# A change to a kernel

A Trainium2 kernel in raw Bass. Each change is traced through the code before it is run; then its result is given, and at the end why.

## The inputs

From the reference program:

~~~python
kernel_name = 'mk_cond_resid_d1_seqx_r2_3a38c0'
_drawn_inputs = setup_inputs
def setup_inputs(seed: int=0):
    np.random.seed(seed)
    _w = jnp.asarray
    def _rec_inputs():
        import jax
        import jax.numpy as jnp
        _rk = jax.random.key(seed)
        x = -0.0003929 + 0.9999 * jax.random.normal(jax.random.fold_in(_rk, 1), (8, 1024, 512), jnp.float32)
        _lenS = 1024 - jax.random.randint(jax.random.fold_in(_rk, 7), (8,), 0, max(1, 1024 // 4) + 1, jnp.int32)
        _lenS2 = 1024 - jax.random.randint(jax.random.fold_in(_rk, 8), (8,), 0, max(1, 1024 // 4) + 1, jnp.int32)
        itok_BxS_2_50255 = jax.random.randint(jax.random.fold_in(_rk, 11), (8, 1024), 2, 25128, jnp.int32)
        cond_1024 = -0.00920427 + 1.00102 * jax.random.normal(jax.random.fold_in(_rk, 12), (8, 512), jnp.float32)
        return (x, itok_BxS_2_50255, cond_1024)
    x, itok_BxS_2_50255, cond_1024 = _rec_inputs()
    def _L0_cond_setup():
        import jax, jax.numpy as jnp
        import numpy as np
        HASH_PRIME = 5099
        MIN_CAPACITY = 4
        key = jax.random.key(seed)
        ks = jax.random.split(key, 8)
        B, T, D, F, E = (8, 1024, 512, 1024, 16)
        return {'x': jax.random.normal(ks[0], (B, T, D), dtype=jnp.float32), 'token_ids': jax.random.randint(ks[1], (B, T), 0, 50257, dtype=jnp.int32), 'shift_state': jax.random.normal(ks[2], (B, D), dtype=jnp.float32), 'time_maa_k': jax.random.uniform(ks[3], (D,), dtype=jnp.float32), 'time_maa_r': jax.random.uniform(ks[4], (D,), dtype=jnp.float32), 'w_recept': jax.random.normal(ks[5], (D, D), dtype=jnp.float32) * 0.02, 'w_key': jax.random.normal(ks[6], (E, D, F), dtype=jnp.float32) * 0.02, 'w_value': jax.random.normal(ks[7], (E, F, D), dtype=jnp.float32) * 0.02}
    _L0_cond_all = _L0_cond_setup()
    _L0_cond_in = {k: v for k, v in _L0_cond_all.items() if k in ('time_maa_k', 'time_maa_r', 'w_recept', 'w_key', 'w_value')}
    del _L0_cond_all
    return {'x': x, 'itok_BxS_2_50255': itok_BxS_2_50255, 'cond_1024': cond_1024, 'L0_cond_time_maa_k': _L0_cond_in['time_maa_k'], 'L0_cond_time_maa_r': _L0_cond_in['time_maa_r'], 'L0_cond_w_recept': _L0_cond_in['w_recept'], 'L0_cond_w_key': _L0_cond_in['w_key'], 'L0_cond_w_value': _L0_cond_in['w_value']}
def setup_inputs(seed=0):
    import zlib
    import numpy as np
    out = dict(_drawn_inputs(seed))
    spreads = {}
    factors = {'cond_1024': 8.0, 'L0_cond_time_maa_r': 8.0, 'L0_cond_w_recept': 6.101}
    for name, (base, spread) in spreads.items():
        noise = np.random.default_rng([zlib.crc32(name.encode()), seed]).standard_normal(out[name].shape)
        drawn = base * np.exp(spread * noise) if base else spread * noise
        out[name] = jnp.asarray(drawn.astype(out[name].dtype))
    for name, factor in factors.items():
        out[name] = (out[name] * factor).astype(out[name].dtype)
    return out
~~~

## The kernel

This version passes the check below. Parts that the changes do not touch are left out, as marked.

~~~python
import math
from contextlib import ExitStack
import concourse.bass as bass
from concourse import mybir
F32 = mybir.dt.float32
F32R = mybir.dt.float32r
BF16 = mybir.dt.bfloat16
I32 = mybir.dt.int32
ALU = mybir.AluOpType
ACT = mybir.ActivationFunctionType
AX_X = mybir.AxisListType.X
HASH_PRIME = 5099
P = 128
RAW_SLOTS = 3
H_SLOTS = 3
# ... lines 16 to 22 stand in the diff
    N = B * T
    C = N // E
    J = N // P
    ST = C // P
    A = N // P
    G = N // C
    Q = P // BLOCK
# ... lines 30 to 36 stand in the diff
    assert DQ == KD * BLOCK
    unhash = pow(HASH_PRIME, -1, E)
# ... lines 39 to 47 stand in the diff
    SIG_AFTER = [(KD + 1, KD + 2, KD + 3, KD + 3)] + [
        tuple(g * KD + a for a in (KD + 2, KD + 2, KD + 3, KD + 3)) for g in range(1, G)]
    FIRST_XK = (60, 61, 62, 63)
    FIRST_KEY = (46, 49, 52, 55)
    TAIL = ((0, D // 2), (D // 2, D))
    with ExitStack() as ctx:
        def sb(name, shape, dt):
            return ctx.enter_context(nc.sbuf_tensor(name, shape, dt))
        def psum(name):
# ... lines 57 to 63 stand in the diff
        sigmoid_table = sb("sigmoid_table", [P, 1], F32)
# ... lines 65 to 70 stand in the diff
        with ExitStack() as phase1:
            def p1(name, shape, dt=F32):
                phase1_words.append(math.prod(shape[1:]))
                return phase1.enter_context(nc.sbuf_tensor(name, shape, dt))
            xT = p1("xT", [P, X_SLOTS, KD, 1 + C])
            wr_raw = p1("wr_raw", [P, KD, D])
            wr_hi = p1("wr_hi", [P, KD, D], F32R)
            wr_lo = p1("wr_lo", [P, KD, D], F32R)
            mix = p1("mix", [P, MIX_SLOTS, C])
            xr_hi = p1("xr_hi", [P, 2, KD, C], F32R)
            xr_lo = p1("xr_lo", [P, 2, KD, C], F32R)
        pair_odd = sb("pair_odd", [P, SB, 2 * DQ], F32)
        wv_hi = sb("wv_hi", [P, KF, D], F32R)
        wv_lo = sb("wv_lo", [P, KF, D], F32R)
        hid = sb("hid", [P, H_SLOTS, C], F32)
        h_hi = sb("h_hi", [P, KF, C], F32R)
        h_lo = sb("h_lo", [P, KF, C], F32R)
        sb("phase1_rest", [P, sum(phase1_words) - 4 * KF * C - H_SLOTS * C - SB * 2 * DQ], F32)
# ... lines 89 to 96 stand in the diff
            prod = rt("prod", [P, E, J])
            tri = rt("tri", [P, P], BF16)
# ... lines 99 to 130 stand in the diff
        wk_lo = sb("wk_lo", [P, KD, F], F32R)
        xrow = sb("xrow", [P, ST, D], F32)
        pair_even = sb("pair_even", [P, SB, 2 * DQ], F32)
        prev_t = sb("prev_t", [P, 2, C], F32)
        cur_t = sb("cur_t", [P, 2, C], F32)
        xk_hi = sb("xk_hi", [P, KD, C], F32R)
        xk_lo = sb("xk_lo", [P, KD, C], F32R)
        pair = [pair_even, pair_odd]
        acc = [psum(f"acc{i}") for i in range(BANKS)]
# ... lines 140 to 147 stand in the diff
            return acc[(G * ST + e * (KF + ST) + m) % BANKS]
        def down_bank(e, t):
            return up_bank(e, KF + t)
        s_ids = sem("s_ids")
        s_maak = sem("s_maak")
        s_wrec = [sem(f"s_wrec{k}") for k in range(KD)]
        s_mix_left = sem("s_mix_left")
        s_maar = sem("s_maar")
        s_x_left = sem("s_x_left")
        s_zeros = sem("s_zeros")
        s_keep = sem("s_keep")
        s_left = sem("s_left")
        s_hi_left = sem("s_hi_left")
        s_lo_left = sem("s_lo_left")
        s_term = sem("s_term")
        s_raw = [sem(f"s_raw{i}") for i in range(RAW_SLOTS)]
        s_x = [[sem(f"s_x{b}{k}") for k in range(KD)] for b in range(X_SLOTS)]
        s_store = [sem(f"s_store{t}") for t in range(ST)]
        s_cur = [sem(f"s_cur{t}") for t in range(ST)]
        s_pair = [sem(f"s_pair{b}") for b in range(2)]
# ... lines 168 to 185 stand in the diff
        s_hi_right = sem("s_hi_right")
        s_mix = sem("s_mix")
        s_rhi = sem("s_rhi")
        s_rlo = sem("s_rlo")
        s_R = sem("s_R")
        s_sig = sem("s_sig")
        s_whi = sem("s_whi")
        s_wlo = sem("s_wlo")
        s_block = sem("s_block")
        s_xdiff = sem("s_xdiff")
        s_xk = sem("s_xk")
        s_xhi = sem("s_xhi")
        s_xlo = sem("s_xlo")
        s_U = sem("s_U")
        s_relu = sem("s_relu")
        s_sq = sem("s_sq")
        s_hhi = sem("s_hhi")
# ... lines 203 to 208 left out
        def _(sp):
            def load_group(g, k):
                if g >= X_SLOTS:
                    sp.wait_ge(s_mix, KD * (g - X_SLOTS) + k + 1)
                first = g * C + g // GB
                rows = slice(k * P, (k + 1) * P)
                if g == 0 and k == 0:
                    sp.dma_start(xT[:, 0, 0, 1 + HALF:1 + C], xs_t[rows, 1 + HALF:1 + C]).then_inc(
                        s_x[0][0], 16)
                else:
                    sp.dma_start(xT[:, g % X_SLOTS, k, :],
                                 xs_t[rows, first:first + 1 + C]).then_inc(s_x[g % X_SLOTS][k], 16)
            def store_gates(g):
                for t in range(ST):
                    sp.wait_ge(s_sig, g * ST + t + 1)
                    sp.dma_start(gates[g * C + t * P:g * C + (t + 1) * P, :],
# ... lines 225 to 227 left out
            def load_weight(n):
                e, c = divmod(n, NCH)
                if n >= RAW_SLOTS:
                    sp.wait_ge(s_wlo, n - RAW_SLOTS + 1)
                slot = raw[:, n % RAW_SLOTS, :]
                if c < KD:
                    sp.dma_start(slot, key[e, c]).then_inc(s_raw[n % RAW_SLOTS], 16)
                else:
                    sp.dma_start(slot.rearrange("p (i d) -> p i d", i=FPC),
                                 value[e, c - KD]).then_inc(s_raw[n % RAW_SLOTS], 16)
            def load_w_recept(k):
                sp.dma_start(wr_raw[:, k, :], w_recept_t[k * P:(k + 1) * P, :]).then_inc(s_wrec[k], 16)
            sp.dma_start(xT[:, 0, 0, 0:1 + HALF], xs_t[0:P, 0:1 + HALF]).then_inc(s_x_left, 16)
            load_w_recept(0)
            load_group(0, 0)
            for k in range(1, KD):
                load_group(0, k)
                load_w_recept(k)
            for k in range(KD):
                load_group(1, k)
            sp.dma_start(id_i, ids.rearrange("b (q j) -> (b q) j", j=J)).then_inc(s_ids, 16)
            sp.dma_start(maak[:, :], maa_k[:, :]).then_inc(s_maak, 16)
            for k in range(KD):
                load_group(2, k)
            for g in range(G):
                if g == 3:
                    for n in range(RAW_SLOTS):
                        load_weight(n)
                if g + X_SLOTS < G:
                    for k in range(KD):
                        load_group(g + X_SLOTS, k)
                for c in range(KD):
# ... lines 260 to 265 stand in the diff
                sp.wait_ge(s_scat[t], 16 * E)
            sp.wait_ge(s_scat[ST - 1], 16 * (E - 1 + len(TAIL)))
# ... lines 268 to 278 stand in the diff
            pool.tensor_copy(xr_hi[:, 0, 0, 0:HALF], mix[:, 0, 0:HALF]).then_inc(s_hi_left, 1)
# ... lines 280 to 304 stand in the diff
                                        bass.IndirectOffsetOnAxis(rows[:, a:a + 1], 0)).then_inc(s, 16)
            def gather_cur(e, t):
                if e > 0:
                    pool.wait_ge(s_scat[t], 16 * e)
                gather(x, e, t, row_tok, xrow[:, t, :], s_cur[t])
            def gather_gate(e, t):
                if e > 0:
                    pool.wait_ge(s_res, (e - 1) * ST + t + 1)
                gather(gates, e, t, row_tok, gate[:, t, :], s_gat[t])
            def gather_pairs(e):
                if e >= 2:
                    pool.wait_ge(s_block, 2 * KD * (e - 1))
                for i in range(SB):
                    a = e * SB + i
                    pool.indirect_dma_start(pair[e % 2][:, i, :], None, pairs,
                                            bass.IndirectOffsetOnAxis(row_pair[:, a:a + 1], 0)).then_inc(
                                                s_pair[e % 2], 16)
            def scatter(e, t):
                a = e * ST + t
                pool.wait_ge(s_res, e * ST + t + 1)
                pool.indirect_dma_start(out, bass.IndirectOffsetOnAxis(row_tok[:, a:a + 1], 0),
                                        xrow[:, t, :], None).then_inc(s_scat[t], 16)
            def scatter_tail(part):
                lo, hi = TAIL[part]
                t = ST - 1
                a = E * ST - 1
                pool.wait_ge(s_res, E * ST + part)
# ... lines 332 to 339 stand in the diff
            gather_pairs(1)
            for t in range(ST):
                pool.wait_ge(s_store[t], 16 * G)
            for t in range(ST):
                gather_gate(0, t)
            for e in range(E):
                if e + 2 < E:
                    gather_pairs(e + 2)
                for t in range(ST):
                    if e + 1 == E and t + 1 == ST:
                        for part in range(len(TAIL)):
                            scatter_tail(part)
                        continue
                    scatter(e, t)
                    if e + 1 < E:
                        gather_gate(e + 1, t)
                        if t > 0:
# ... lines 357 to 366 left out
        def _(act):
            def term(n):
                g, k = divmod(n, KD)
# ... lines 370 to 372 left out
                    act.wait_ge(s_keep, 1)
                if n >= MIX_SLOTS:
                    act.wait_ge(s_rlo, n - MIX_SLOTS + 1)
                act.activation(mix[:, n % MIX_SLOTS, first:C], xT[:, g % X_SLOTS, k, 1 + first:1 + C],
                               ACT.Copy, scale=keep_r[:, k:k + 1]).then_inc(s_term, 1)
            def split_xr(n):
                g, k = divmod(n, KD)
                act.wait_ge(s_mix, n + 1)
                if g >= 2:
                    act.wait_ge(s_R, ST * (g - 1))
                act.copy(xr_hi[:, g % 2, k, :], mix[:, n % MIX_SLOTS, :]).then_inc(s_rhi, 1)
            def sigmoid(g, t):
                act.wait_ge(s_R, g * ST + t + 1)
                if g > 0:
                    act.wait_ge(s_store[t], 16 * g)
                act.activation(gate[:, t, :], receptance_bank(g, t)[:, :], ACT.Sigmoid).then_inc(s_sig, 1)
            def split_weight(n):
# ... lines 390 to 396 stand in the diff
                    act.wait_ge(s_D, ST * e)
                act.copy(weight_dst(n, wk_hi, wv_hi), raw[:, n % RAW_SLOTS, :]).then_inc(s_whi, 1)
            def split_xk(e, k):
                act.wait_ge(s_xk, e * KD + k + 1)
                if e > 0:
                    act.wait_ge(s_U, KF * e)
                act.copy(xk_hi[:, k, :], prev_t[:, k % 2, :]).then_inc(s_xhi, 1)
            def relu(n):
                act.wait_ge(s_U, n + 1)
                if n >= H_SLOTS:
                    act.wait_ge(s_hlo, n - H_SLOTS + 1)
                act.activation(hid[:, n % H_SLOTS, :], up_bank(*divmod(n, KF))[:, :], ACT.Relu).then_inc(s_relu, 1)
            def split_hidden(n):
                act.wait_ge(s_sq, n + 1)
                act.copy(h_hi[:, n % KF, :], hid[:, n % H_SLOTS, :]).then_inc(s_hhi, 1)
            def split_w_recept(k):
                act.wait_ge(s_wrec[k], 16)
# ... lines 414 to 448 left out
                        split_weight(e * NCH + KD + m)
                split_hidden(n)
                if e + 1 < E:
                    w = (e + 1) * NCH
                    for k in range(KD):
                        split_weight(w + k)
                        split_xk(e + 1, k)
        @block.vector
        def _(dve):
            steps = [0]
            v = {name: t[:, :] for name, t in wide.items()}
            def step(ins, read_next=True):
                steps[0] += 1
                ins.then_inc(s_route, 1)
                if read_next:
                    dve.wait_ge(s_route, steps[0])
            def over_j(w):
# ... lines 466 to 512 stand in the diff
                step(dve.tensor_tensor_scan(v["drop_cum"], v["ones_j"], v["drop"], 0.0, ALU.mult,
                                            ALU.add))
                dve.tensor_copy(drop_total[:, :], v["drop_cum"][:, J - 1:J]).then_inc(s_drops, 1)
                step(dve.tensor_scalar(v["keep"], v["within"], float(C), None, ALU.is_lt), False)
                yield
                dve.wait_ge(s_count, 2)
                step(dve.tensor_scalar(v["drop_rank"], v["drop_cum"], drop_ps[:, 0:1], -1.0,
# ... lines 520 to 578 stand in the diff
                before, here = xT[:, 0, 0, 0:HALF], xT[:, 0, 0, 1:1 + HALF]
                factor = maar[:, 0:1]
                dve.wait_ge(s_x_left, 16)
                dve.tensor_tensor(slot, before, here, ALU.subtract).then_inc(s_left, 1)
                dve.wait_ge(s_left, 1)
                dve.wait_ge(s_maar, 16)
                dve.scalar_tensor_tensor(slot, slot, factor, here, ALU.mult, ALU.add).then_inc(s_mix_left, 1)
            def split_left():
                dve.wait_ge(s_hi_left, 1)
                dve.tensor_tensor(xr_lo[:, 0, 0, 0:HALF], mix[:, 0, 0:HALF],
                                  xr_hi[:, 0, 0, 0:HALF].bitcast(F32), ALU.subtract).then_inc(s_lo_left, 1)
            def mix_xr(n):
                g, k = divmod(n, KD)
                first = HALF if n == 0 else 0
                slot = mix[:, n % MIX_SLOTS, first:C]
                dve.wait_ge(s_term, n + 1)
                dve.scalar_tensor_tensor(slot, xT[:, g % X_SLOTS, k, first:C], maar[:, k:k + 1],
                                         slot, ALU.mult, ALU.add).then_inc(s_mix, 1)
            def split_xr(n):
                g, k = divmod(n, KD)
# ... lines 599 to 603 left out
                dve.tensor_tensor(xr_lo[:, g % 2, k, first:C], mix[:, n % MIX_SLOTS, first:C],
                                  xr_hi[:, g % 2, k, first:C].bitcast(F32),
                                  ALU.subtract).then_inc(s_rlo, 1)
            def split_weight(n):
                dve.wait_ge(s_whi, n + 1)
                dve.tensor_tensor(weight_dst(n, wk_lo, wv_lo), raw[:, n % RAW_SLOTS, :],
                                  weight_dst(n, wk_hi, wv_hi).bitcast(F32), ALU.subtract).then_inc(s_wlo, 1)
            def mix_xk(e, c):
# ... lines 612 to 617 left out
                for half, dst in enumerate((prev, cur)):
                    first = half * DQ + c * BLOCK
                    dve.transpose(dst.rearrange("p (s r) -> p s r", r=BLOCK),
                                  pair[e % 2][:, :, first:first + BLOCK]).then_inc(s_block, 1)
                dve.wait_ge(s_block, 2 * n + 2)
                dve.tensor_tensor(prev, prev, cur, ALU.subtract).then_inc(s_xdiff, 1)
                dve.wait_ge(s_xdiff, n + 1)
                dve.scalar_tensor_tensor(prev, prev, maak[:, c:c + 1], cur,
                                         ALU.mult, ALU.add).then_inc(s_xk, 1)
            def split_xk(e, k):
                dve.wait_ge(s_xhi, e * KD + k + 1)
                dve.tensor_tensor(xk_lo[:, k, :], prev_t[:, k % 2, :], xk_hi[:, k, :].bitcast(F32),
                                  ALU.subtract).then_inc(s_xlo, 1)
            def square(n):
                dve.wait_ge(s_relu, n + 1)
                h = hid[:, n % H_SLOTS, :]
                dve.tensor_tensor(h, h, h, ALU.mult).then_inc(s_sq, 1)
            def split_hidden(n):
                dve.wait_ge(s_hhi, n + 1)
                dve.tensor_tensor(h_lo[:, n % KF, :], hid[:, n % H_SLOTS, :],
                                  h_hi[:, n % KF, :].bitcast(F32), ALU.subtract).then_inc(s_hlo, 1)
            def result(e, t):
# ... lines 640 to 643 left out
                dve.scalar_tensor_tensor(gate[:, t, :], down_bank(e, t)[:, :], mask[:, n:n + 1], gate[:, t, :],
                                         ALU.mult, ALU.mult).then_inc(s_y, 1)
                dve.wait_ge(s_y, n + 1)
                dve.tensor_tensor(xrow[:, t, :], gate[:, t, :], xrow[:, t, :], ALU.add).then_inc(s_res, 1)
            def split_w_recept(k):
                dve.wait_ge(s_wrhi, k + 1)
                dve.tensor_tensor(wr_lo[:, k, :], wr_raw[:, k, :], wr_hi[:, k, :].bitcast(F32),
                                  ALU.subtract).then_inc(s_wrlo, 1)
            def result_tail(part):
                lo, hi = TAIL[part]
                t = ST - 1
                n = E * ST - 1
                bank = down_bank(E - 1, t + part)
                dve.wait_ge(s_D, n + 1 + part)
                if part == 0:
                    dve.wait_ge(s_gat[t], 16 * E)
                    dve.wait_ge(s_cur[t], 16 * E)
                dve.scalar_tensor_tensor(gate[:, t, lo:hi], bank[:, 0:hi - lo], mask[:, n:n + 1],
                                         gate[:, t, lo:hi], ALU.mult, ALU.mult).then_inc(s_y, 1)
                dve.wait_ge(s_y, n + 1 + part)
                dve.tensor_tensor(xrow[:, t, lo:hi], gate[:, t, lo:hi], xrow[:, t, lo:hi],
# ... lines 665 to 670 stand in the diff
            mix_xr(0)
            mix_xr(1)
            split_xr(0)
            for n in range(1, 2 * KD):
                if n > 1:
                    mix_xr(n)
# ... lines 677 to 682 stand in the diff
                if n + 1 < G * KD:
                    mix_xr(n + 1)
                if n < G * KD:
                    split_xr(n)
                if r in FIRST_KEY:
                    split_weight(FIRST_KEY.index(r))
                if r in DVE_ROUTE:
                    next(route)
                if r == FIRST_XK[0]:
                    dve.wait_ge(s_maak, 16)
                    mix_xk(0, 0)
                    mix_xk(0, 1)
                elif r == FIRST_XK[1]:
                    split_xk(0, 0)
                    mix_xk(0, 2)
                elif r == FIRST_XK[2]:
                    split_xk(0, 1)
# ... lines 700 to 703 left out
            for e in range(E):
# ... lines 705 to 714 left out
                if e + 1 == E:
                    for t in range(ST - 1):
                        result(e, t)
                    for part in range(len(TAIL)):
                        result_tail(part)
# ... lines 720 to 736 left out
        def _(pe):
# ... lines 738 to 741 left out
            def warm():
                pe.wait_ge(s_zeros, 1)
                for i in range(WARM):
                    pe.matmul(rt_bank[:, :], zeros[:, 0:P], zeros[:, P:P + C], start=True, stop=True)
# ... lines 746 to 771 left out
            def receptance(g, k):
                pe.wait_ge(s_rlo, g * KD + k + 1)
                if g == 0:
                    pe.wait_ge(s_wrlo, k + 1)
                for t in range(ST):
                    if k == 0 and g * ST + t >= BANKS:
                        pe.wait_ge(s_sig, g * ST + t - BANKS + 1)
                    rows = slice(t * P, (t + 1) * P)
                    mm = triple(receptance_bank(g, t)[:, :], xr_hi[:, g % 2, k, rows], xr_lo[:, g % 2, k, rows],
                                wr_hi[:, k, :], wr_lo[:, k, :], k == 0, k == KD - 1)
                    if k == KD - 1:
                        mm.then_inc(s_R, 1)
            def count():
                pe.wait_ge(s_totals, 1)
                pe.matmul(count_ps[:, 0:E], tri[:, :], totals[:, :], start=True, stop=True)
                pe.matmul(count_ps[:, E:2 * E], ones[:, :], totals[:, :], start=True,
                          stop=True).then_inc(s_count, 1)
            def count_drops():
# ... lines 790 to 810 stand in the diff
                    pe.wait_ge(s_relu, e * KF + 1)
                elif e == 0:
                    pe.wait_ge(s_sig, G * ST + m - BANKS + 1)
                elif m < BANKS - ST:
                    pe.wait_ge(s_relu, (e - 1) * KF + KF + ST - BANKS + m + 1)
                else:
                    pe.wait_ge(s_y, (e - 1) * ST + m - (BANKS - ST) + 1)
                cols = slice(m * P, (m + 1) * P)
                for k in range(KD):
                    if m == 0:
                        pe.wait_ge(s_wlo, e * NCH + k + 1)
                        pe.wait_ge(s_xlo, e * KD + k + 1)
                    mm = triple(up_bank(e, m)[:, :], wk_hi[:, k, cols], wk_lo[:, k, cols], xk_hi[:, k, :],
                                xk_lo[:, k, :], k == 0, k == KD - 1)
                mm.then_inc(s_U, 1)
            def down(e, t):
                pe.wait_ge(s_relu, e * KF + KF + t - BANKS + 1)
                rows = slice(t * P, (t + 1) * P)
                for k in range(KF):
# ... lines 830 to 833 left out
                    mm = triple(down_bank(e, t)[:, :], h_hi[:, k, rows], h_lo[:, k, rows], wv_hi[:, k, :], wv_lo[:, k, :],
                                k == 0, k == KF - 1)
                mm.then_inc(s_D, 1)
            def down_tail(part):
                lo, hi = TAIL[part]
                t = ST - 1
                bank = down_bank(E - 1, t + part)
                pe.wait_ge(s_relu, (E - 1) * KF + KF + t + part - BANKS + 1)
                rows = slice(t * P, (t + 1) * P)
                for k in range(KF):
                    mm = triple(bank[:, 0:hi - lo], h_hi[:, k, rows], h_lo[:, k, rows],
                                wv_hi[:, k, lo:hi], wv_lo[:, k, lo:hi], k == 0, k == KF - 1)
                mm.then_inc(s_D, 1)
            warm()
            for g in range(G):
                for k in range(KD):
                    if g == 0 and k == 0:
                        receptance_left()
                    elif g == 0 and k < KD - 1:
# ... lines 853 to 860 stand in the diff
                for m in range(KF):
                    up(e, m)
                for t in range(ST):
                    if e + 1 == E and t + 1 == ST:
                        for part in range(len(TAIL)):
                            down_tail(part)
                    else:
                        down(e, t)
def kernel(**inputs):
    import numpy as _np
    import concourse.bacc as _bacc
    from concourse import mybir as _mybir
    from concourse.bass_utils import run_bass_kernel_spmd as _run
    x = _np.asarray(inputs["x"])
    cond = _np.asarray(inputs["cond_1024"])
    w_key = _np.asarray(inputs["L0_cond_w_key"])
    B, T, D = x.shape
    E, _, F = w_key.shape
    xs = _np.concatenate([cond[:, None, :], x], axis=1)
    q, c, r = P // BLOCK, D // P, BLOCK
# ... lines 881 to 896 left out
    args = [nc.dram_tensor(name, a.shape, _mybir.dt.from_np(a.dtype), kind="ExternalInput").ap()
            for name, a in arrays.items()]
    out = nc.dram_tensor("out", (B * T, D), _mybir.dt.float32, kind="ExternalOutput").ap()
    gates = nc.dram_tensor("gates", (B * T, D), _mybir.dt.float32, kind="Internal").ap()
# ... lines 901 to 903 left out
~~~

## The check

Each version is built for the chip and then run in the instruction-level simulator with its race detector on. The run must end, and the outputs must be finite and agree with the reference within bounds. A version can fail by a data race, a semaphore race, a deadlock, NaN or inf, wrong values, a read of memory that it has not written, or a refusal by the build. The simulator fills memory that was never written with NaN and refuses most reads of bytes that still belong to an earlier tile.

## Change 1, to the kernel above

~~~diff
--- before.py
+++ after.py
@@ -16,7 +16,6 @@
 X_SLOTS = 3
 BLOCK = 32
 MIX_SLOTS = 5
-JB = 2
 def moe_token_shift(nc, x, pairs, xs_t, ids, maa_k, maa_r, w_recept_t, w_key, w_value, out, gates):
     B, T = ids.shape
     E, D, F = w_key.shape
@@ -30,7 +29,7 @@
     DQ = D // Q
     SB = C // BLOCK
     GB = T // C
-    JG = J // JB
+    SLOT_BLOCKS = N // BLOCK
     KD, KF = D // P, F // P
     assert E & (E - 1) == 0 and E * C == N and T & (T - 1) == 0 and T % J == 0 and T % C == 0
     assert D == 512 and F == 2 * D and ST == KD == Q == 4 and KF == 8 and G == 16
@@ -39,9 +38,10 @@
     CHUNK = F
     FPC = CHUNK // D
     NCH = KD + KF // FPC
-    N_CONST = 8
-    PE_COUNT, PE_DROP, PE_INVERT, PE_SPREAD = 12, 22, 41, 44
-    DVE_ROUTE = (6, 8, 14, 16, 18, 19, 24, 25, 26, 28, 29, 30, 32, 33, 34, 36, 37, 42, 45)
+    N_CONST = 5
+    PE_COUNT, PE_DROP = 7, 11
+    DVE_ROUTE = (0, 4, 6, 9, 11, 12)
+    ROWS_AFTER = 10
     HALF = C // 2
     WARM = 8
     BANKS = 7
@@ -57,7 +57,6 @@
             return ctx.enter_context(nc.psum_tensor(name, [P, 512], F32))
         def sem(name):
             return ctx.enter_context(nc.semaphore(name))
-        ident = sb("ident", [P, P], F32)
         maar = sb("maar", [P, KD], F32)
         keep_r = sb("keep_r", [P, KD], F32)
         maak = sb("maak", [P, KD], F32)
@@ -65,6 +64,11 @@
         mask = sb("mask", [P, A], F32)
         row_tok = sb("row_tok", [P, A], I32)
         row_pair = sb("row_pair", [P, E * SB], I32)
+        tok_id = sb("tok_id", [P, J], F32)
+        place = sb("place", [P, J], I32)
+        tok_rows = sb("tok_rows", [P, SLOT_BLOCKS], F32)
+        quarter = sb("quarter", [P, 1], F32)
+        tok_of_place = nc.dram_tensor("tok_of_place", (N, 1), F32, kind="Internal").ap()
         raw = sb("raw", [P, RAW_SLOTS, CHUNK], F32)
         gate = sb("gate", [P, ST, D], F32)
         phase1_words = []
@@ -89,8 +93,6 @@
         with ExitStack() as routing:
             def rt(name, shape, dt=F32):
                 return routing.enter_context(nc.sbuf_tensor(name, shape, dt))
-            residue = rt("residue", [P, E], I32)
-            residue_b = rt("residue_b", [P, E], BF16)
             segment = rt("segment", [P, E, J], BF16)
             onehot = rt("onehot", [P, E, J], BF16)
             cum = rt("cum", [P, E, J])
@@ -99,32 +101,18 @@
             ones = rt("ones", [P, P], BF16)
             totals = rt("totals", [P, E], BF16)
             drop_total = rt("drop_total", [P, 1], BF16)
-            index_b = rt("index_b", [P, P, JB], BF16)
-            index_j = rt("index_j", [P, J], BF16)
-            oh_b = rt("oh_b", [P, JG, P, JB], BF16)
-            oh_a = rt("oh_a", [P, JG, A, JB], BF16)
-            oh_aw = rt("oh_aw", [P, JG, 2, A, JB], BF16)
-            b_b = rt("b_b", [P, J], BF16)
-            a_b = rt("a_b", [P, J], BF16)
             wide = {name: rt(name, [P, J], dt) for name, dt in (
                 ("id_i", I32), ("id_low", I32), ("id_low_b", BF16), ("e_i", I32), ("e_f", F32),
                 ("slot_keep", F32), ("within", F32), ("keep", F32), ("drop", F32), ("drop_cum", F32),
                 ("drop_rank", F32), ("slot_drop", F32), ("slot_diff", F32), ("slot_i", I32),
-                ("b_i", I32), ("a_i", I32), ("ones_j", F32))}
+                ("block_i", I32), ("ones_j", F32))}
             slot_base = rt("slot_base", [P, E])
             off = rt("off", [P, E])
             filled = rt("filled", [P, E])
             empty = rt("empty", [P, E])
             empty_incl = rt("empty_incl", [P, E])
             empty_excl = rt("empty_excl", [P, E])
-            lane = rt("lane", [P, 1])
             slot_pos = rt("slot_pos", [P, ST])
-            select = rt("select", [P, Q, Q, BLOCK])
-            lane_i = rt("lane_i", [P, 1], I32)
-            quarter_i = rt("quarter_i", [P, 1], I32)
-            quarter = rt("quarter", [P, 1])
-            tok_j = rt("tok_j", [P, A])
-            tok_f = rt("tok_f", [P, A])
             zeros = rt("zeros", [P, P + C], BF16)
         id_i = wide["id_i"][:, :]
         wk_hi = sb("wk_hi", [P, KD, F], F32R)
@@ -140,8 +128,6 @@
         rt_bank = psum("rt_bank")
         count_ps = rt_bank[:, 0:2 * E]
         drop_ps = rt_bank[:, 2 * E:2 * E + 1]
-        inv_ps = rt_bank[:, P:P + 2 * A]
-        tok_ps = rt_bank[:, 2 * P:2 * P + Q * A]
         def receptance_bank(g, t):
             return acc[(g * ST + t) % BANKS]
         def up_bank(e, m):
@@ -168,18 +154,21 @@
         s_gat = [sem(f"s_gat{t}") for t in range(ST)]
         s_scat = [sem(f"s_scat{t}") for t in range(ST)]
         s_zero = sem("s_zero")
-        s_ident = sem("s_ident")
         s_table = sem("s_table")
         s_const = sem("s_const")
-        s_index = sem("s_index")
+        s_tally = sem("s_tally")
+        s_quarter = sem("s_quarter")
+        s_id_low = sem("s_id_low")
+        s_onehot = sem("s_onehot")
+        s_offset = sem("s_offset")
+        s_ranked = sem("s_ranked")
         s_route = sem("s_route")
         s_totals = sem("s_totals")
         s_drops = sem("s_drops")
         s_count = sem("s_count")
-        s_oh = sem("s_oh")
-        s_inv = sem("s_inv")
-        s_tok = sem("s_tok")
-        s_spread = sem("s_spread")
+        s_place = sem("s_place")
+        s_placed = sem("s_placed")
+        s_tok_rows = sem("s_tok_rows")
         s_rows = sem("s_rows")
         s_wrhi = sem("s_wrhi")
         s_wrlo = sem("s_wrlo")
@@ -260,6 +249,12 @@
                     if FIRST_KEY[c] // KD == g:
                         load_weight(RAW_SLOTS + c)
                 store_gates(g)
+                if g == ROWS_AFTER:
+                    sp.wait_ge(s_placed, 16 * J)
+                    for q in range(Q):
+                        sp.dma_start(tok_rows[q * BLOCK:(q + 1) * BLOCK, :],
+                                     tok_of_place.rearrange("(l b) o -> l (b o)", l=BLOCK)).then_inc(
+                                         s_tok_rows, 16)
             for n in range(RAW_SLOTS + KD, E * NCH):
                 load_weight(n)
             for t in range(ST - 1):
@@ -268,11 +263,6 @@
         @block.gpsimd
         def _(pool):
             small_ints = {"allow_small_or_imprecise_dtypes": True}
-            pool.memset(ident[:, :], 0.0).then_inc(s_zero, 1)
-            pool.wait_ge(s_zero, 1)
-            pool.affine_select(out=ident[:, :], in_=ident[:, :], compare_op=ALU.not_equal, fill=1.0,
-                               base=0, pattern=[[-1, P]], channel_multiplier=1).then_inc(s_ident, 1)
-            pool.iota(residue[:, :], [[unhash, E]], base=0, channel_multiplier=0).then_inc(s_table, 1)
             pool.wait_ge(s_maar, 16)
             pool.tensor_scalar(keep_r[:, :], maar[:, :], -1.0, 1.0, ALU.mult, ALU.add).then_inc(s_keep, 1)
             pool.wait_ge(s_mix_left, 1)
@@ -280,25 +270,33 @@
             pool.wait_ge(s_mix, 1)
             pool.tensor_copy(xr_hi[:, 0, 0, HALF:C], mix[:, 0, HALF:C]).then_inc(s_hi_right, 1)
             pool.memset(segment[:, :, :], 1.0).then_inc(s_zero, 1)
-            pool.wait_ge(s_zero, 2)
+            pool.wait_ge(s_zero, 1)
             pool.memset(segment[:, :, 0:1], 0.0).then_inc(s_table, 1)
             pool.memset(tri[:, :], 1.0).then_inc(s_zero, 1)
             pool.memset(ones[:, :], 1.0).then_inc(s_const, 1)
-            pool.wait_ge(s_zero, 3)
+            pool.wait_ge(s_zero, 2)
             pool.affine_select(out=tri[:, :], in_=tri[:, :], compare_op=ALU.is_gt, fill=0.0,
                                base=0, pattern=[[1, P]], channel_multiplier=-1).then_inc(s_const, 1)
             pool.iota(slot_base[:, :], [[C, E]], base=-1, channel_multiplier=0,
                       **small_ints).then_inc(s_const, 1)
             pool.memset(wide["ones_j"][:, :], 1.0).then_inc(s_const, 1)
-            pool.iota(lane[:, :], [[0, 1]], base=0, channel_multiplier=1,
-                      **small_ints).then_inc(s_const, 1)
-            pool.iota(lane_i[:, :], [[0, 1]], base=0, channel_multiplier=1).then_inc(s_const, 1)
             pool.iota(slot_pos[:, :], [[P, ST]], base=0, channel_multiplier=1,
                       **small_ints).then_inc(s_const, 1)
-            pool.iota(index_j[:, :], [[1, J]], base=0, channel_multiplier=0,
-                      **small_ints).then_inc(s_const, 1)
-            pool.iota(index_b[:, :, :], [[1, P], [0, JB]], base=0, channel_multiplier=0,
-                      **small_ints).then_inc(s_index, 1)
+            pool.iota(tok_id[:, :], [[1, J]], base=0, channel_multiplier=J,
+                      **small_ints).then_inc(s_tally, 1)
+            def over_j(w):
+                return w[:, :].unsqueeze(2).to_broadcast([P, w.shape[1], J])
+            pool.wait_ge(s_id_low, 1)
+            pool.tensor_copy(wide["id_low_b"][:, :], wide["id_low"][:, :]).then_inc(s_tally, 1)
+            pool.wait_ge(s_tally, 2)
+            for e in range(E):
+                pool.tensor_scalar(onehot[:, e, :], wide["id_low_b"][:, :], float(unhash * e % E), None,
+                                   ALU.is_equal).then_inc(s_onehot, 1)
+            pool.wait_ge(s_onehot, E)
+            pool.wait_ge(s_offset, 1)
+            pool.tensor_tensor(cum[:, :, :], cum[:, :, :], over_j(off), ALU.add).then_inc(s_tally, 1)
+            pool.wait_ge(s_tally, 3)
+            pool.tensor_tensor(prod[:, :, :], cum[:, :, :], onehot[:, :, :], ALU.mult).then_inc(s_ranked, 1)
             def gather(table, e, t, rows, dst, s):
                 a = e * ST + t
                 pool.indirect_dma_start(dst, None, table,
@@ -332,8 +330,23 @@
                 pool.indirect_dma_start(out, bass.IndirectOffsetOnAxis(row_tok[:, a:a + 1], 0),
                                         xrow[:, t, lo:hi], None,
                                         element_offset=lo).then_inc(s_scat[t], 16)
+            pool.wait_ge(s_place, 1)
+            for j in range(J):
+                pool.indirect_dma_start(tok_of_place, bass.IndirectOffsetOnAxis(place[:, j:j + 1], 0),
+                                        tok_id[:, j:j + 1], None).then_inc(s_placed, 16)
+            pool.wait_ge(s_tok_rows, 16 * Q)
+            pool.wait_ge(s_quarter, Q)
+            pool.tensor_scalar(row_pair[:, :], tok_rows[:, :], float(Q), quarter[:, 0:1], ALU.mult,
+                               ALU.add).then_inc(s_rows, 1)
             pool.wait_ge(s_rows, 1)
             gather_pairs(0)
+            for b in range(Q):
+                lanes = slice(b * BLOCK, (b + 1) * BLOCK)
+                pool.wait_ge(s_rows, 1 + b)
+                pool.tensor_copy(row_tok[lanes, :],
+                                 tok_rows[lanes, :].rearrange("p (a b) -> p b a", b=Q)[:, b, :]).then_inc(
+                                     s_rows, 1)
+            pool.wait_ge(s_rows, 1 + Q)
             for t in range(ST):
                 gather_cur(0, t)
             pool.wait_ge(s_mix, G * KD)
@@ -390,7 +403,7 @@
                 e, c = divmod(n, NCH)
                 act.wait_ge(s_raw[n % RAW_SLOTS], 16 * (n // RAW_SLOTS + 1))
                 if n == 0:
-                    act.wait_ge(s_rows, 1)
+                    act.wait_ge(s_place, 1)
                 if e > 0 and c == 0:
                     act.wait_ge(s_U, KF * e)
                 if e > 0 and c == KD:
@@ -466,47 +479,39 @@
                 return w[:, :].unsqueeze(2).to_broadcast([P, w.shape[1], J])
             def over(w, n):
                 return w.unsqueeze(1).to_broadcast([P, n, w.shape[1]])
-            def by_group(w, n):
-                return w.rearrange("p (g i) -> p g i", i=JB).unsqueeze(2).to_broadcast(
-                    [P, w.shape[1] // JB, n, JB])
-            def each_group(w, n):
-                return w.unsqueeze(1).to_broadcast([P, n, w.shape[1], JB])
             def by_slots(w):
                 return w[:, :, :].rearrange("p e j -> p j e")
             def routing():
+                dve.wait_ge(s_ids, 16)
+                dve.tensor_scalar(v["id_low"], v["id_i"], E - 1, None, ALU.bitwise_and).then_inc(s_id_low, 1)
+                yield
                 dve.wait_ge(s_table, 1)
-                step(dve.tensor_scalar(residue[:, :], residue[:, :], E - 1, None, ALU.bitwise_and))
-                step(dve.tensor_copy(residue_b[:, :], residue[:, :]), False)
-                dve.wait_ge(s_ids, 16)
-                step(dve.tensor_scalar(v["id_low"], v["id_i"], E - 1, None, ALU.bitwise_and))
-                step(dve.tensor_copy(v["id_low_b"], v["id_low"]))
-                step(dve.tensor_tensor(onehot[:, :, :], over(v["id_low_b"], E), over_j(residue_b),
-                                       ALU.is_equal))
-                yield
-                dve.wait_ge(s_table, 2)
                 dve.wait_ge(s_const, N_CONST)
+                dve.wait_ge(s_onehot, E)
                 step(dve.tensor_tensor_scan(cum[:, :, :].rearrange("p e j -> p (e j)"),
                                             segment[:, :, :].rearrange("p e j -> p (e j)"),
                                             onehot[:, :, :].rearrange("p e j -> p (e j)"), 0.0,
                                             ALU.mult, ALU.add))
                 dve.tensor_copy(totals[:, :], cum[:, :, J - 1]).then_inc(s_totals, 1)
+                dve.wait_ge(s_id_low, 1)
                 step(dve.tensor_scalar(v["e_i"], v["id_low"], HASH_PRIME % E, None, ALU.mult))
                 step(dve.tensor_scalar(v["e_i"], v["e_i"], E - 1, None, ALU.bitwise_and))
                 step(dve.tensor_copy(v["e_f"], v["e_i"]), False)
                 yield
                 dve.wait_ge(s_count, 1)
-                step(dve.tensor_tensor(off[:, :], count_ps[:, 0:E], slot_base[:, :], ALU.add), False)
+                dve.tensor_tensor(off[:, :], count_ps[:, 0:E], slot_base[:, :], ALU.add).then_inc(s_offset, 1)
                 step(dve.tensor_scalar(filled[:, :], count_ps[:, E:2 * E], float(C), None, ALU.min))
-                step(dve.tensor_tensor(cum[:, :, :], cum[:, :, :], over_j(off), ALU.add), False)
                 step(dve.tensor_scalar(empty[:, :], filled[:, :], -1.0, float(C), ALU.mult, ALU.add))
-                yield
-                step(dve.tensor_tensor(prod[:, :, :], cum[:, :, :], onehot[:, :, :], ALU.mult), False)
                 step(dve.tensor_tensor_scan(empty_incl[:, :], v["ones_j"][:, 0:E], empty[:, :], 0.0,
                                             ALU.mult, ALU.add))
+                step(dve.tensor_tensor(empty_excl[:, :], empty_incl[:, :], empty[:, :], ALU.subtract), False)
+                step(dve.tensor_tensor(mask[:, :].rearrange("p (e t) -> p e t", t=ST),
+                                       slot_pos[:, :].unsqueeze(1).to_broadcast([P, E, ST]),
+                                       filled[:, :].unsqueeze(2).to_broadcast([P, E, ST]), ALU.is_lt),
+                     False)
                 yield
-                step(dve.tensor_reduce(v["slot_keep"], by_slots(prod), AX_X, ALU.add), False)
-                step(dve.tensor_tensor(empty_excl[:, :], empty_incl[:, :], empty[:, :], ALU.subtract))
-                yield
+                dve.wait_ge(s_ranked, 1)
+                step(dve.tensor_reduce(v["slot_keep"], by_slots(prod), AX_X, ALU.add))
                 step(dve.scalar_tensor_tensor(v["within"], v["e_f"], -float(C), v["slot_keep"],
                                               ALU.mult, ALU.add))
                 step(dve.tensor_scalar(v["drop"], v["within"], float(C), None, ALU.is_ge))
@@ -520,59 +525,18 @@
                                        ALU.add, ALU.add))
                 step(dve.tensor_tensor(prod[:, :, :], over(v["drop_rank"], E), over_j(empty_excl),
                                        ALU.is_ge))
-                yield
                 step(dve.tensor_tensor(prod[:, :, :], prod[:, :, :], over_j(filled), ALU.mult))
                 yield
                 step(dve.tensor_reduce(v["slot_drop"], by_slots(prod), AX_X, ALU.add))
-                yield
                 step(dve.tensor_tensor(v["slot_drop"], v["slot_drop"], v["drop_rank"], ALU.add))
                 step(dve.tensor_tensor(v["slot_diff"], v["slot_keep"], v["slot_drop"], ALU.subtract))
                 step(dve.tensor_tensor(v["slot_diff"], v["slot_diff"], v["keep"], ALU.mult))
                 step(dve.tensor_tensor(v["slot_i"], v["slot_diff"], v["slot_drop"], ALU.add))
-                step(dve.tensor_scalar(v["a_i"], v["slot_i"], P.bit_length() - 1, None,
+                step(dve.tensor_scalar(v["block_i"], v["slot_i"], BLOCK.bit_length() - 1, None,
                                        ALU.logical_shift_right), False)
-                step(dve.tensor_scalar(v["b_i"], v["slot_i"], P - 1, None, ALU.bitwise_and))
-                step(dve.tensor_copy(a_b[:, :], v["a_i"]), False)
-                step(dve.tensor_copy(b_b[:, :], v["b_i"]))
-                yield
-                dve.wait_ge(s_index, 1)
-                for q in range(4):
-                    js = slice(q * J // 4, (q + 1) * J // 4)
-                    gs = slice(q * JG // 4, (q + 1) * JG // 4)
-                    step(dve.tensor_tensor(oh_b[:, gs, :, :], by_group(b_b[:, js], P),
-                                           each_group(index_b[:, :, :], JG // 4), ALU.is_equal), q == 3)
-                    yield
-                step(dve.tensor_tensor(oh_a[:, :, :, :], by_group(a_b[:, :], A),
-                                       each_group(index_b[:, 0:A, :], JG), ALU.is_equal))
-                yield
-                step(dve.tensor_scalar(oh_aw[:, :, 0, :, :], oh_a[:, :, :, :], lane[:, 0:1], None,
-                                       ALU.mult), False)
-                yield
-                dve.tensor_tensor(oh_aw[:, :, 1, :, :], oh_a[:, :, :, :], by_group(index_j[:, :], A),
-                                  ALU.mult).then_inc(s_oh, 1)
-                step(dve.tensor_tensor(mask[:, :].rearrange("p (e t) -> p e t", t=ST),
-                                       slot_pos[:, :].unsqueeze(1).to_broadcast([P, E, ST]),
-                                       filled[:, :].unsqueeze(2).to_broadcast([P, E, ST]), ALU.is_lt),
-                     False)
-                yield
-                dve.wait_ge(s_ident, 1)
-                step(dve.tensor_copy(select[:, :, :, :],
-                                     ident[:, :].rearrange("p (b r) -> p b r", b=Q).unsqueeze(2)
-                                     .to_broadcast([P, Q, Q, BLOCK])), False)
-                dve.wait_ge(s_inv, 1)
-                step(dve.tensor_copy(tok_j[:, :], inv_ps[:, A:2 * A]))
-                dve.scalar_tensor_tensor(tok_f[:, :], inv_ps[:, 0:A], float(J), tok_j[:, :],
-                                         ALU.mult, ALU.add).then_inc(s_tok, 1)
-                dve.wait_ge(s_tok, 1)
-                step(dve.tensor_copy(row_tok[:, :], tok_f[:, :]))
-                step(dve.tensor_scalar(quarter_i[:, :], lane_i[:, :], BLOCK.bit_length() - 1, None,
-                                       ALU.logical_shift_right))
-                step(dve.tensor_copy(quarter[:, :], quarter_i[:, :]))
-                yield
-                dve.wait_ge(s_spread, 1)
-                dve.tensor_scalar(row_pair[:, :].rearrange("p (a b) -> p b a", b=Q),
-                                  tok_ps[:, :].rearrange("p (b a) -> p b a", b=Q), float(Q),
-                                  quarter[:, 0:1], ALU.mult, ALU.add).then_inc(s_rows, 1)
+                step(dve.tensor_scalar(v["slot_i"], v["slot_i"], BLOCK - 1, SLOT_BLOCKS.bit_length() - 1,
+                                       ALU.bitwise_and, ALU.logical_shift_left))
+                dve.tensor_tensor(place[:, :], v["slot_i"], v["block_i"], ALU.bitwise_or).then_inc(s_place, 1)
                 yield
             def mix_left():
                 slot = mix[:, 0, 0:HALF]
@@ -665,6 +629,8 @@
                                   ALU.add).then_inc(s_res, 1)
             route = routing()
             dve.memset(zeros[:, :], 0.0).then_inc(s_zeros, 1)
+            for q in range(Q):
+                dve.memset(quarter[q * BLOCK:(q + 1) * BLOCK, :], float(q)).then_inc(s_quarter, 1)
             mix_left()
             split_left()
             split_w_recept(0)
@@ -677,6 +643,8 @@
                 if n < KD:
                     split_w_recept(n)
                 split_xr(n)
+                if n - KD in DVE_ROUTE:
+                    next(route)
             mix_xr(2 * KD)
             for r in range(KD, G * KD):
                 n = r + KD
@@ -790,21 +758,6 @@
                 pe.wait_ge(s_drops, 1)
                 pe.matmul(drop_ps[:, 0:1], tri[:, :], drop_total[:, :], start=True,
                           stop=True).then_inc(s_count, 1)
-            def invert():
-                pe.wait_ge(s_oh, 1)
-                for j in range(J):
-                    jg, i = divmod(j, JB)
-                    mm = pe.matmul(inv_ps[:, 0:2 * A], oh_b[:, jg, :, i],
-                                   oh_aw[:, jg, :, :, i].rearrange("p h a -> p (h a)"),
-                                   start=(j == 0), stop=(j == J - 1))
-                mm.then_inc(s_inv, 1)
-            def spread():
-                pe.wait_ge(s_tok, 1)
-                for b in range(Q):
-                    mm = pe.matmul(tok_ps[:, b * A:(b + 1) * A],
-                                   select[:, b, :, :].rearrange("p q r -> p (q r)"), tok_f[:, :],
-                                   start=True, stop=True)
-                mm.then_inc(s_spread, 1)
             def up(e, m):
                 n = e * KF + m
                 if m == BANKS:
@@ -853,8 +806,7 @@
                         receptance_passes(k)
                     else:
                         receptance(g, k)
-                    for part, at in ((count, PE_COUNT), (count_drops, PE_DROP),
-                                     (invert, PE_INVERT), (spread, PE_SPREAD)):
+                    for part, at in ((count, PE_COUNT), (count_drops, PE_DROP)):
                         if g * KD + k == at:
                             part()
             for e in range(E):
~~~

### Trace

1. Hunks in order.
- `JB` goes; `SLOT_BLOCKS = N // BLOCK` replaces `JG`. N=8192, C=512, J=64, A=64, ST=Q=KD=4, E=G=SB=16, so SLOT_BLOCKS=256.
- `N_CONST` 8 to 5, PE steps 7 and 11, a new `DVE_ROUTE`, `ROWS_AFTER = 10`.
- `ident` goes; `tok_id`, `place`, `tok_rows`, `quarter` and DRAM `tok_of_place` come, outside the `routing` stack.
- Many routing tensors go, as do `inv_ps` and `tok_ps`; semaphores are exchanged.
- SP reads `tok_of_place` into `tok_rows` after group 10.
- Pool: constants trimmed; it builds `onehot`, adds `off`, forms `prod`, scatters 64 columns, builds `row_pair` and `row_tok`.
- ACT `split_weight(0)` waits `s_place`, not `s_rows`.
- DVE routing is cut to six parts ending in `place`; four `quarter` memsets and an early `next(route)` are added.
- PE loses `invert` and `spread`.

2. Space. Long-lived additions are 256+256+1024+4 bytes, less 512 for `ident`. After the routing stack, `wk_hi` through `xk_lo` take 80 KiB, above the shrunken routing tensors, so they set the peak. Phase 1 is 92208 bytes, raw 12288, gate 8192, that tail 81920, and small tensors about 3.1 KB: about 197.7 KB against about 208 KiB. It fits.

3. Constant counts. `s_const` increments are `ones`, `tri`'s affine_select, `slot_base`, `ones_j`, `slot_pos`: five, matching `N_CONST`. `s_zero` is 1 after the segment memset and 2 after `tri`; the waits are 1 and 2. `s_table` has one increment and one wait of 1. `s_tally`: iota gives 1, the copy 2, the add 3, all from Pool, each wait being for the full count issued so far. All agree.

4. Generator trips. Yields: after `id_low`, after `e_f`, after `mask`, after `keep`, after the `filled` multiply, after `place`: six. Calls: `if n - KD in DVE_ROUTE` with n=1..7 gives -3..3, so only 0 (n=4). The r loop starts at 4 and hits 4, 6, 9, 11, 12. Six calls, six yields, so no StopIteration and `place` is emitted at r=12.

5. Can the early positions deadlock? Part 1 needs only `s_ids`, whose DMA SP issues after group 1. Pool then runs `id_low_b` and sixteen `onehot` compares. Part 2 at r=4 comes after `split_xr(8)`; ACT's copy for n=8 needs `s_R` 4, which PE gives in group 0. PE's `count` follows `receptance(1,3)`, which needs `s_rlo` 8, given at n=7, so PE stalls for `s_totals` with nothing DVE needs still behind it.
Part 3 at r=6 needs `s_count` 1; `split_xr(10)` again needs `s_R` 4 only. Part 4 at r=9 follows `split_xr(13)`, needing `s_R` 8, finished before `count`; it waits `s_ranked`, which needs `s_offset` from part 3. Part 4 issues `s_drops`; PE takes it after step 11, which needs `s_rlo` 12, already given. Part 5 at r=11 follows `split_xr(15)`, whose own copy waits `s_R` 8, and gets `s_count` 2. ACT's interleaving is partly left out; on the printed waits there is no cycle.

6. Does SP's stop make a cycle? At g=10 SP has issued `load_group(13, k)` and all stores of group 10, then waits `s_placed` for 16*64=1024. Pool's 64 scatters need only `s_place` from r=12. Pool then waits `s_tok_rows` 64, from SP's four DMAs. DVE's first use of pairs is at r=60. SP can be delayed, but nothing in Pool's path to `s_placed` waits for a later SP load.

7. Cross-engine handover of `cum`. DVE scans `cum` with `step`, then copies totals with `s_totals`. Might Pool's `cum + off` overtake that read? The `off` write waits `s_count` 1, which PE raises after `s_totals`; Pool waits `s_offset`. Ordered. `prod`: Pool writes, `s_ranked` 1, DVE reduces, and only then rewrites it in part 5. `id_low` has `s_id_low` on both readers.

8. RAW inside DVE. `off` uses its own semaphore and has no DVE reader. `empty_excl` and `mask` are `step(..., False)`, but later steps wait the cumulative `s_route`. `block_i` is also False; the following `slot_i` step waits for the total count including it before `bitwise_or`. The in-place `slot_i` shift follows `block_i`'s read of it on the same engine with no wait between them.

9. Values. `unhash`: 5099 mod 16 is 11, inverse 3; `unhash * e % E` equals the old `residue & 15`. `place = (slot & 31) << 8 | slot >> 5`, range 0..8191, a bijection. For slot 0 it is 0; slot 33 gives 257; slot 8191 gives 31*256+255=8191. `tok_id[p, j] = 64p + j` matches `(b q) j` ids. `tok_rows[32q + l, b]` is `tok_of_place[256l + b]`, the token of slot 32b+l.
The old `row_pair` at column 4a+b used slot 128a+32b+r: the same. `row_tok` for lanes of block b takes columns 4a+b, giving slot 128a+p. Right. `quarter` memsets 0..3 on starts 0, 32, 64, 96 reproduce `lane >> 5`. Every float stays below 32768, exact in fp32.

10. Scatter ordering. The 64 DMAs share `s_placed`, and the Trainium skill's DMA page warns that partial counts of shared semaphores mean nothing. The only wait is the full 1024, so that warning is met. Do the scatters collide? Every token owns a separate slot, since E*C=N and the slots are a permutation, so each row is named once and none remains NaN. SP's read follows all writes; Pool's use follows all 64 increments of `s_tok_rows`.

11. Reuse of routing memory. `wk_hi`, `xrow`, `pair_even` overlay routing tensors. Are any readers alive after `s_place`? DVE's routing is complete at its last instruction; Pool's routing reads ended before `s_ranked`; PE's reads of `tri`, `ones`, `totals`, `drop_total`, `zeros` precede `s_count` 2 on an in-order queue. `place`, `tok_id`, `tok_rows`, `quarter` survive outside. The ACT wait and Pool's own `pool.wait_ge(s_place, 1)` cover the new writers.

12. PSUM and legality. `drop_ps` is written after `s_drops`, issued behind DVE's reads of `count_ps`, so the bank is quiet. Pool touches SBUF only. Its compare, broadcast add and multiply are elementwise operations on matching partitions; `row_pair` uses a [P,1] scalar. `s_rows` goes 1 to 5, each wait met by Pool's preceding increments. Whether Pool accepts a pointer scalar or a one-element indirect row the Trainium skill does not say; this leaves residual doubt.

13. Weighing: no printed access is left unordered, counts match and the mapping is the same. The riskiest new access is SP's read of `tok_of_place`, closed by `sp.wait_ge(s_placed, 16 * J)`; the overlay is closed by `act.wait_ge(s_place, 1)`. The forecast is a pass, with a refused Pool form as the main remaining risk.

Verdict before the run: it passes the check (chance of passing: 86 in 100).

### Result

The version failed with a data race.

~~~text
RaceCondition: Serialization hazard (Pool instruction with Q7 core 2 reading SBUF partitions 32-47 then Pool instruction with Q7 core 0 reading SBUF partitions 32-47): the earlier instruction completes at semaphore $138 >= 256 and engine Pool has only waited for $138 >= 0 when the current instruction issues; two Q7 cores both reading, or both writing, the same 16 SBUF partitions at the same time can corrupt data and hang the Pool engine (seen on trn2 hardware). Make the Pool engine wait for the earlier instruction's completion before it issues the current one.
Earlier instruction:
I-852 :  PL DMACopy out=[dt.float32@pair_even_set+3840:[[4096, 128], [1, 256]]] in=[dt.float32@pairs_set:[[256, 32768], [1, 256]], dt.int32@row_pair_set+15:[[256, 128], [1, 1]], R[Pool_last_index_850]] queue=qPoolDynamic mode=Copy oob_is_err=True cce_op=AluOpType.bypass single_packet=False ant_dge_precooked=False  update:S[s_pair0]+=16
Current instruction:
I-856 :  PL TensorCopy wait:S[s_rows]>=2 out=[dt.int32@row_tok_set+2048:[[64, 32], [1, 64]]] in=[dt.float32@tok_rows_set+8193:[[256, 32], [4, 64]]]  update:S[s_rows]++1
~~~

## Trying a fix

I-852 is the last of the sixteen gathers of `gather_pairs(0)`: core 2 reads `row_pair` on partitions 32-47, complete only at `s_pair[0]` 16 * 16 = 256. I-856 is the `row_tok` copy for b = 1. Its operand starts at partition 32, so core 0 takes 32-47. Its wait, `s_rows` >= 2, counts the multiply and the b = 0 copy, no gather. The added lines `lanes = slice(b * BLOCK, (b + 1) * BLOCK)` after `gather_pairs(0)` set this off; b = 2 and 3 repeat it. A repair must complete full-width Pool work before shifted copies, and these before the next gather. Moving the gathers behind `s_rows` >= 1 + Q avoids waiting for their data. The 64 scatters also read `place` and get a direct `s_placed` wait.

~~~diff
--- before.py
+++ after.py
@@ -335,10 +335,9 @@
                 pool.indirect_dma_start(tok_of_place, bass.IndirectOffsetOnAxis(place[:, j:j + 1], 0),
                                         tok_id[:, j:j + 1], None).then_inc(s_placed, 16)
+            pool.wait_ge(s_placed, 16 * J)
             pool.wait_ge(s_tok_rows, 16 * Q)
             pool.wait_ge(s_quarter, Q)
             pool.tensor_scalar(row_pair[:, :], tok_rows[:, :], float(Q), quarter[:, 0:1], ALU.mult,
                                ALU.add).then_inc(s_rows, 1)
-            pool.wait_ge(s_rows, 1)
-            gather_pairs(0)
             for b in range(Q):
                 lanes = slice(b * BLOCK, (b + 1) * BLOCK)
@@ -348,4 +347,5 @@
                                      s_rows, 1)
             pool.wait_ge(s_rows, 1 + Q)
+            gather_pairs(0)
             for t in range(ST):
                 gather_cur(0, t)
~~~

The scatters complete at `s_placed` 1024 and the multiply at `s_rows` 1 before the first copy; each copy waits for its predecessor, and the gathers start at `s_rows` 5, so no two cores share partitions. The new Pool wait needs only scatters already issued, so it adds no cycle, and no count or allocation changes. A fault further on that this one hid remains the main risk, though the other printed handovers look ordered. Chance of passing: 85 in 100.

The patched version passed the check.

The run confirms that completing the copies before the first gathers clears the hazard; it was not run on a chip. The patch cures the fault, giving up the overlap of those gathers with the copies. The added `s_placed` wait, not tested alone, repeats an order that SP's wait already gives. "must complete full-width Pool work" is too strong: DVE could make the copies. "no two cores share partitions" holds only at one time.

## Why change 1 failed

The deciding rule comes from the message: two Q7 cores may not both read, or both write, the same 16 partitions at once. Before the change DVE wrote `row_tok` and `row_pair`, so no shifted Pool copy existed. A chip is exposed too: the message reports corruption and a Pool hang seen on trn2, and the GPSIMD page of the Trainium skill says consecutive Pool instructions are no barrier between cores.

The trace in hindsight. No step paired `gather_pairs(0)` with the copies after it. Step 12 came closest: "`s_rows` goes 1 to 5, each wait met by Pool's preceding increments". That is true, but a wait that can be met need not cover the preceding instruction.

Step 9 examined `row_tok[lanes, :]` only for values. Step 12's "matching partitions" is true of the compare, add and multiply that it names, which all start at partition 0, and the copies' inputs and outputs match too. What it did not ask is which core serves each band when the printed slice starts at 32, 64 or 96.

Step 13's "no printed access is left unordered" is therefore false. The access that failed was the copy's read of `tok_rows` against the gather's read of `row_pair`, not the SP read that the step calls the riskiest. The residual doubt was put on a refused Pool operand, which did not occur. The GPSIMD page warns of a read after another core's write; the read-read form comes from the message. Steps 2, 3 and 4, on space, counts and routing positions, hold on recount.

Step 11's list of overlays is inexact: by the printed shapes the routing tensors now take about 18.5 KB, so if tensors are laid out in the order of the code, `wk_hi` and the start of `wk_lo` cover them, and `xrow` and `pair_even` do not. Its conclusion that the new writers are ordered is unaffected, and the patched version passed with it.

To carry over. When a change puts a Pool instruction on a partition slice that does not start at 0, recount each core's 16-partition band from that start. Where an earlier Pool instruction, an indirect DMA included, has another core read a band that the new one reads, or write a band that it writes, check that Pool has waited for the earlier one's completion, directly or through another engine's wait. Check later Pool instructions against the new one in the same way.
